# A change to a kernel

A Trainium2 kernel in raw Bass. Each change is traced through the code before it is run; then its result is given, and at the end why.

## The inputs

The reference program's inputs, by name, type and shape:

~~~text
L0_attn_x: float32 [32, 256, 128]
L0_attn_Wq: float32 [128, 128]
L0_attn_bq: float32 [128]
L0_attn_Wk: float32 [128, 128]
L0_attn_bk: float32 [128]
L0_attn_Wv: float32 [128, 128]
L0_attn_bv: float32 [128]
L0_attn_Wo: float32 [128, 128]
L0_attn_bo: float32 [128]
L0_ffn_w1_w: float32 [512, 128]
L0_ffn_w1_s: float32 [512]
L0_ffn_w2_w: float32 [512, 128]
L0_ffn_w2_s: float32 [512]
L0_ffn_h1_w: float32 [512, 512]
L0_ffn_h1_s: float32 [512]
L0_ffn_h2_w: float32 [512, 512]
L0_ffn_h2_s: float32 [512]
L0_ffn_w3_w: float32 [128, 512]
L0_ffn_w3_s: float32 [128]
~~~

## The kernel

This version passes the check below. Parts that the changes do not touch are left out, as marked.

~~~python
from contextlib import ExitStack
import numpy as np
import concourse.bass as bass
from concourse import mybir
F32 = mybir.dt.float32
F32R = mybir.dt.float32r
BF16 = mybir.dt.bfloat16
I32 = mybir.dt.int32
ALU = mybir.AluOpType
ACT = mybir.ActivationFunctionType
AX_X = mybir.AxisListType.X
P = 128
B, T, D = 32, 256, 128
H, HD = 16, 8
FF = 512
KT = FF // P
PAIRS = B // 2
TOK = 2 * T
TT = TOK // P
U, C = 4, 4
BIG = -(2.0 ** 100)
LOWEST = -3.0e38
EPS = 1e-5
Q_PARTS, K_PARTS = "hlh", "hhl"
MAX_FIRST, MAX_STEP = 15, 16
AFTER_S = {
    0: [("gu", 0), ("pv", 1, 3)], 1: [("gu", 1), ("araw", 1), ("ghi", 0)], 2: [("gu", 2), ("atr", 1), ("anorm", 1), ("ghi", 1)],
    3: [("gu", 3), ("ghi", 2)], 4: [("atT", 1), ("ghi", 3), ("table", "gelu")],
    5: [("wo",), ("h", 1, 0)], 6: [("h", 1, 1), ("qx",)], 7: [("h", 1, 2), ("qq",)],
    8: [("h", 1, 3), ("qstack",)], 9: [("qk",), ("kstack",)], 10: [("h", 2, 0), ("mT", 0)],
    11: [("h", 2, 1), ("zt", 1), ("lnstat", 1), ("rstd", 1)], 12: [("h", 2, 2)], 13: [("lnnorm", 1), ("h", 2, 3)],
    14: [("qv",), ("table", "exp")],
}
AFTER_ST = {
    0: [("w3",)], 1: [("mT", 1), ("res2",)], 4: [("zt", 2), ("lnstat", 2)], 5: [("rstd", 2)],
    6: [("x1t",)], 7: [("lnnorm", 2)], 8: [("xload",), ("x1split",)], 11: [("araw", 0)], 13: [("atr", 0), ("anorm", 0)],
    15: [("atT", 0), ("table", "silu")],
}
HP = H // 2
CAST_AT, LO_AT = 10, (1, 2, 4, 5, 6, 7)
def make_schedule():
    steps = []
    for n in range(2 * HP):
        steps.append(("s", n // HP, n % HP))
        if n % HP == HP - 1:
            steps.append(("max", n // HP))
        if n == CAST_AT:
            steps.append(("w_hi",))
        steps += AFTER_S.get(n, [])
    for n in range(2 * HP):
        steps.append(("st", n // HP, n % HP))
        steps.append(("sel", n // HP, n % HP))
        if n % 2 == 1:
            g = n // 2 - 2
            if g >= 0:
                steps.append(("pv", g // U, g % U))
            if g == 2 * U - 3:
                steps.append(("pv", 1, U - 2))
        if n in LO_AT:
            steps.append(("w_lo", LO_AT.index(n)))
        steps += AFTER_ST.get(n, [])
    return steps
SCHEDULE = make_schedule()
STAGE_L = [("pv", 1, 3), ("araw", 1), ("atr", 1), ("anorm", 1), ("atT", 1),
           ("wo",), ("zt", 1), ("lnstat", 1), ("rstd", 1), ("lnnorm", 1), ("x1t",), ("x1split",)]
PAIR_OF_STAGE = {"Q": 1, "A": 0, "L": -1, "F": -2, "X": 2, "T": 0, "W": 0}
def stage_of(s):
    if s in STAGE_L:
        return "L"
    if s[0] in ("qx", "qq", "qstack", "qk", "kstack", "qv"):
        return "Q"
    if s[0] in ("gu", "ghi", "h", "w3", "res2", "zt", "lnstat", "rstd", "lnnorm"):
        return "F"
    return {"xload": "X", "table": "T", "w_hi": "W", "w_lo": "W"}.get(s[0], "A")
F_UNITS = [(n, m) for m in range(KT) for n in ("g", "u")] + [
    ("h", i, m) for i in (1, 2) for m in range(KT)] + [("w3",), ("zt", 2)]
F_BY_ACT = [u for u in F_UNITS if u[0] in "gh"]
ONE_KINDS = ("qx", "qq", "qk", "qv", "mT", "atr", "atT", "wo", "zt", "x1t")
TABLES = [s for s in SCHEDULE if s[0] == "table"]
ONE_UNITS = [s for s in SCHEDULE if s[0] in ONE_KINDS and s != ("zt", 2)]
def build_layer(nc, x, wq, wk, wv, wo, vecs, bv, w1, w2, h1, h2, w3, qrows, krows, out):
    ctx = ExitStack()
    with ctx:
        def sb(name, shape, dt=F32):
            return ctx.enter_context(nc.sbuf_tensor(name, shape, dt))
        def sem(name):
            return ctx.enter_context(nc.semaphore(name))
        class Signal:
            def __init__(self, name, per, unit=1):
                self.sem, self.per, self.unit = sem(name), per, unit
            def wait(self, eng, pair, k=None):
                v = (pair * self.per + (self.per if k is None else k)) * self.unit
                if isinstance(v, int) and v <= 0:
                    return
                eng.wait_ge(self.sem, v)
        wq_sb, wk_sb = sb("wq_sb", [P, D]), sb("wk_sb", [P, D])
        wv_sb, wo_sb = sb("wv_sb", [P, D]), sb("wo_sb", [P, D])
# ... lines 98 to 105 left out
        SPLIT = (("w1", FF), ("w2", FF), ("h1", KT * FF), ("h2", KT * FF), ("w3", KT * D))
        w_hi = {n: sb(n + "_hi", [P, c], F32R) for n, c in SPLIT}
        w_lo = {n: sb(n + "_lo", [P, c], F32R) for n, c in SPLIT}
        lo_max = sb("lo_max", [P, sum(c for _, c in SPLIT) // FF])
# ... lines 110 to 124 left out
        raw = sb("raw", [P, TOK])
# ... lines 126 to 129 left out
        st6 = [sb(f"st6_{i}", [P, TT, 6]) for i in (1, 2)]
        mv = [sb(f"mv{i}", [P, TT, 2]) for i in (1, 2)]
        ve = [sb(f"ve{i}", [P, TT]) for i in (1, 2)]
        rstd = [sb(f"rstd{i}", [P, TT]) for i in (1, 2)]
        x1 = sb("x1", [P, TT, D])
        x1T = [sb(f"x1T{i}", [P, TOK]) for i in range(2)]
        x1hi, x1lo = sb("x1hi", [P, TOK], F32R), sb("x1lo", [P, TOK], F32R)
# ... lines 137 to 140 left out
        o_tok = sb("o_tok", [P, TT, D])
        ps = ctx.enter_context(nc.psum_tensor("ps", [P, 8, TOK], F32))
        SCORE, FB, PVB, ONE = ((0, 1), (2, 3)), (4, 5), 6, 7
        LN_BANK = (ONE, FB[1])
        proj_in = sem("proj_in")
        rows_in = sem("rows_in")
        ffn_in = sem("ffn_in")
# ... lines 148 to 150 left out
        split_hi, split_lo, split_mx = sem("split_hi"), sem("split_lo"), sem("split_mx")
# ... lines 152 to 159 left out
        s_full = Signal("s_full", 2 * HP)
        s_free = Signal("s_free", 2 * HP)
# ... lines 162 to 166 left out
        t_free = Signal("t_free", 2 * HP)
        masked = Signal("masked", 2 * HP)
        pv_done = Signal("pv_done", 8)
        raw_ready = Signal("raw_ready", 2)
        at_full = Signal("at_full", 4)
# ... lines 172 to 176 left out
        f_full = Signal("f_full", 4 * KT)
        f_act = Signal("f_act", len(F_BY_ACT))
        f_dve = Signal("f_dve", KT)
        zT_ready = [Signal(f"zT{i}_ready", 1) for i in (1, 2)]
# ... lines 181 to 184 left out
        ln_part = [Signal(f"ln{i}_part", TT) for i in (1, 2)]
        x1T_ready = Signal("x1T_ready", 1)
        x1hi_ready = Signal("x1hi_ready", 1)
        x1lo_ready = Signal("x1lo_ready", 1)
# ... lines 189 to 193 left out
        one_read = {("qx",): (xT_ready, 1), ("qq",): (qklo_ready, 1), ("qk",): (qklo_ready, 2),
                    ("qv",): (v_ready, 2), ("mT", 0): (mT_ready, 1), ("mT", 1): (mT_ready, 2),
                    ("atr", 0): (attn_ready, 4), ("atr", 1): (attn_ready, 8),
                    ("atT", 0): (attT_ready, 1), ("atT", 1): (attT_ready, 2),
                    ("wo",): (zT_ready[0], 1), ("x1t",): (x1T_ready, 1), ("zt", 1): (ln_part[0], TT)}
        def wait_one(eng, s, t, stages, before):
            uses = [(v, t - 1) for v in ONE_UNITS if stage_of(v) in before]
            uses += [(v, t) for v in ONE_UNITS[:ONE_UNITS.index(s)] if stage_of(v) in stages]
            if uses:
                v, of = uses[-1]
                signal, k = one_read[v]
                signal.wait(eng, of + PAIR_OF_STAGE[stage_of(v)], k)
        def wait_score_banks(eng, n, pair):
            if n < 2:
                t_free.wait(eng, pair - 1, n - 2 + 2 * HP + 1)
            elif n < 2 * HP + 2:
                s_free.wait(eng, pair, n - 1)
            else:
                t_free.wait(eng, pair, n - 2 * HP - 1)
        def wait_f_bank(eng, unit, pair):
            n = F_UNITS.index(unit)
            if n < 2:
                pair = pair - 1
            last = F_UNITS[n - 2]
            if last in F_BY_ACT:
                f_act.wait(eng, pair, F_BY_ACT.index(last) + 1)
            elif last == ("w3",):
                zT_ready[1].wait(eng, pair)
            elif last == ("zt", 2):
                ln_part[1].wait(eng, pair)
            else:
                f_dve.wait(eng, pair, last[1] + 1)
        def first_slot(slot):
            slot(-1, 1, "QX", "")
        def weight_slots(slot):
            slot(0, 0, "AQXW", "QX")
            slot(1, 1, "ALQXW", "AQX")
        def later_slots(eng, slot):
            full = "ALQFX"
            slot(2, 0, full, "ALQX")
            slot(3, 1, full, full)
            for t in range(4, PAIRS - 2):
                slot(t, t % 2, full, full)
            slot(PAIRS - 2, 0, "ALQF", full)
            slot(PAIRS - 1, 1, "ALF", "ALQF")
            slot(PAIRS, 0, "LF", "ALF")
            slot(PAIRS + 1, 1, "F", "LF")
        def steps(t, par, stages):
            for s in SCHEDULE:
                stage = stage_of(s)
                if stage in stages or stage == "T":
                    d = PAIR_OF_STAGE[stage]
                    yield s, t + d, (par + d) % 2
        spare = [b[:] for b in (raw, attT, zT[0], x1T[0])] + [b[:].rearrange("p j d -> p (j d)") for b in (x1, o_tok)] + [
            hf[:, m, :] for m in range(KT)] + [zT[1][:]]
        pieces = [(name, slice(c, c + FF)) for name, cols in SPLIT for c in range(0, cols, FF)]
        staged = [(name, cols, buf) for (name, cols), buf in zip(pieces, spare)]
        assert len(pieces) == len(spare) <= 2 * len(LO_AT)
        steps_passed = {n: sem("passed_" + n) for n in ("sp", "dve", "pool")}
        def carry(eng, name):
            eng.sem_inc(steps_passed[name], 1)
        block = ctx.enter_context(nc.Block())
        @block.sync
        def _(sp):
            def load_x(q):
                sp.dma_start(x_tok[:], x[q]).then_inc(x_loaded.sem, 16)
            load_x(0)
            for dst, src in ((wq_sb, wq), (vec_sb, vecs), (wk_sb, wk), (wv_sb, wv)):
                sp.dma_start(dst[:], src).then_inc(proj_in, 16)
            sp.dma_start(bv_sb[:], bv.broadcast_to([P, D])).then_inc(proj_in, 16)
            for i, src in enumerate((qrows, krows)):
                sp.dma_start(sg[:, i, :], src).then_inc(rows_in, 16)
            sp.wait_ge(rows_done, ROWS_DONE)
            def slot(t, par, stages, before):
                for s, q, p in steps(t, par, stages):
                    kind = s[0]
                    if kind == "xload":
                        q_full.wait(sp, q - 1, 1)
                        carry(sp, "sp")
                        load_x(q)
                    elif kind in ("qstack", "kstack"):
                        w = ("qstack", "kstack").index(kind)
                        stack = (qs, ks)[w][p]
                        t_full.wait(sp, q - 2)
                        carry(sp, "sp")
                        if q == 1 and w == 0:
                            sp.wait_ge(rows1_done, 2 * U)
                            carry(sp, "sp")
                        qklo_ready.wait(sp, q, w + 1)
                        carry(sp, "sp")
                        for part, letter in enumerate((Q_PARTS, K_PARTS)[w]):
                            src = (qk_hi if letter == "h" else qk_lo)[w]
                            sp.dma_start(stack[part::4, :, :].bitcast(F32),
                                         src[:].bitcast(F32)).then_inc(stacked.sem, 16)
                        if w == 0:
                            sp.dma_start(stack[MAX_FIRST::MAX_STEP, :, :].bitcast(F32),
                                         no_max[:].bitcast(F32)).then_inc(stacked.sem, 16)
                    elif kind == "mT":
                        b = s[1]
                        mT_ready.wait(sp, q, b + 1)
                        carry(sp, "sp")
                        sp.dma_start(qs[p][MAX_FIRST::MAX_STEP, :, b * T:(b + 1) * T].bitcast(F32),
                                     mT_sb[:].bitcast(F32)).then_inc(m_sent.sem, 16)
                    elif kind == "lnnorm" and s[1] == 2:
                        ln_part[1].wait(sp, q)
                        carry(sp, "sp")
                        sp.dma_start(out[q], o_tok[:]).then_inc(stored.sem, 16)
# ... lines 301 to 309 left out
        def _(pe):
            def slot_program(split_weights):
# ... lines 312 to 324 left out
                def slot(t, par, stages, before):
                    for s, q, p in steps(t, par, stages):
# ... lines 327 to 334 left out
                        elif kind in ("qq", "qk"):
                            w = ("qq", "qk").index(kind)
                            xT_ready.wait(pe, q)
                            pe.matmul(ps[:, ONE, :], (wq_sb, wk_sb)[w][:], xT[p][:],
                                      start=True, stop=True).then_inc(q_full.sem, 1)
                        elif kind == "qv":
                            for j in range(TT):
                                last = pe.matmul(ps[:, ONE, j * P:(j + 1) * P], xT[p][:, j * P:(j + 1) * P],
                                                 wv_sb[:], start=True, stop=True)
                            last.then_inc(q_full.sem, 1)
                        elif kind == "s":
                            _, b, n = s
                            u, banks = n // 2, SCORE[n % 2]
                            if (b, n) == (0, 0):
                                stacked.wait(pe, q)
                            wait_score_banks(pe, HP * b + n, q)
                            heads = []
                            for e, bank in enumerate(banks):
                                c = 2 * (n % 2) + e
# ... lines 354 to 359 left out
                            for bank, qr, kr in heads:
                                last = pe.matmul(ps[:, bank, T:T + P], qr[:, 0:P], kr[:, 0:P], start=False,
                                                 stop=True, skip_group_check=True)
                            last.then_inc(s_full.sem, 1)
                        elif kind == "mT":
                            b = s[1]
# ... lines 366 to 370 left out
                        elif kind == "st":
                            _, b, n = s
                            u, banks = n // 2, SCORE[n % 2]
                            if n == 0:
                                m_sent.wait(pe, q, b + 1)
                            wait_score_banks(pe, 2 * HP + HP * b + n, q)
                            for e, bank in enumerate(banks):
                                c = 2 * (n % 2) + e
                                qr = qs[p][32 * c:32 * c + 32, u, b * T:(b + 1) * T]
# ... lines 380 to 385 left out
                        elif kind == "pv":
                            _, b, u = s
                            half, odd = u // 2, u % 2
                            masked.wait(pe, q, HP * b + 2 * u + 2)
                            if u == 0:
                                if b == 0:
                                    v_ready.wait(pe, q)
                                raw_ready.wait(pe, q, b)
                            o = half * T
                            for kb in (0, 1):
                                for c in range(C):
                                    acc = ps[32 * c:32 * c + 32, PVB, o + P * kb:o + T]
                                    pr = pt[u][:, c, P:P + T] if kb == 0 else pt[u][:, c, 0:P]
                                    last = pe.matmul(acc, vst[p][:, 2 * b + kb, u, c, :], pr,
                                                     start=(kb == 0 and not odd), stop=(kb == 1 and odd == 1),
                                                     skip_group_check=True)
                            last.then_inc(pv_done.sem, 1)
                        elif kind == "atr":
                            raw_ready.wait(pe, q, s[1] + 1)
                            for j in range(4):
                                last = pe.transpose(ps[:, ONE, j * P:(j + 1) * P], raw[:, j * P:(j + 1) * P],
                                                    ident[:])
                            last.then_inc(at_full.sem, 1)
                        elif kind == "atT":
                            attn_ready.wait(pe, q, 4 * s[1] + 4)
                            for j in range(2):
                                last = pe.transpose(ps[:, ONE, j * P:(j + 1) * P], attn[:, j, :], ident[:])
                            last.then_inc(at_full.sem, 1)
                        elif kind == "wo":
                            if q == 0:
                                pe.wait_ge(ffn_in, 16 * (1 + len(staged)))
                            attT_ready.wait(pe, q)
                            pe.matmul(ps[:, ONE, :], wo_sb[:], attT[:], start=True, stop=True
                                      ).then_inc(l_full.sem, 1)
                        elif kind == "zt":
                            n = s[1] - 1
                            if n:
                                wait_f_bank(pe, s, q)
                            zT_ready[n].wait(pe, q)
                            for j in range(TT):
                                last = pe.transpose(ps[:, LN_BANK[n], j * P:(j + 1) * P],
                                                    zT[n][:, j * P:(j + 1) * P], ident[:])
                            last.then_inc((l_full, e_full)[n].sem, 1)
                        elif kind == "x1t":
                            ln_part[0].wait(pe, q)
                            for j in range(TT):
                                last = pe.transpose(ps[:, ONE, j * P:(j + 1) * P], x1[:, j, :], ident[:])
                            last.then_inc(l_full.sem, 1)
                        elif kind == "gu":
                            m = s[1]
                            for name, unit in (("w1", ("g", m)), ("w2", ("u", m))):
                                wait_f_bank(pe, unit, q)
                                ff_group(ps[:, FB[unit[0] == "u"], :], name, [m * P],
                                         lambda k: x1hi[:], lambda k: x1lo[:],
                                         lambda k: x1hi_ready.wait(pe, q),
                                         lambda k: x1lo_ready.wait(pe, q)).then_inc(f_full.sem, 1)
                        elif kind == "h":
                            _, layer, m = s
                            wait_f_bank(pe, s, q)
                            src = (layer + 1) % 2
                            def wait_hi(k):
                                if m == 0 and layer == 1:
                                    h0hi_ready.wait(pe, q, k + 1)
                                elif m == 0:
                                    hhi_ready.wait(pe, q, k + 1)
                            def wait_lo(k):
                                if m == 0:
                                    hlo_ready.wait(pe, q, KT * (layer - 1) + k + 1)
# ... lines 454 to 480 left out
        def _(act):
# ... lines 482 to 486 left out
            def slot(t, par, stages, before):
                for s, q, p in steps(t, par, stages):
                    kind = s[0]
                    if kind == "qx":
                        q_full.wait(act, q, 1)
                        zT_ready[0].wait(act, q - 2)
                        nc.scalar.copy(xT[p][:], ps[:, ONE, :]).then_inc(xT_ready.sem, 1)
                    elif kind in ("qq", "qk"):
                        w = ("qq", "qk").index(kind)
                        q_full.wait(act, q, 2 + w)
                        stacked.wait(act, q - 1)
                        nc.scalar.activation(qk_hi[w][:], ps[:, ONE, :], ACT.Identity, bias=qk_bias[w]
                                             ).then_inc(qkhi_ready.sem, 1)
                    elif kind == "st":
                        _, b, n = s
                        u, c = n // 2, 2 * (n % 2)
                        first, last = SCORE[n % 2]
                        t_full.wait(act, q, HP * b + n + 1)
                        if c == 0:
                            pv_done.wait(act, q, U * (b - 1) + u + 1)
                        nc.scalar.activation(pt[u][:, c:c + 2, :], ps[:, first:last + 1, 0:3 * P],
                                             ACT.Exp).then_inc(t_free.sem, 1)
                    elif s == ("araw", 1):
                        pv_done.wait(act, q)
                        at_full.wait(act, q, 1)
                        nc.scalar.copy(raw[:], ps[:, PVB, :]).then_inc(raw_ready.sem, 1)
                    elif kind == "table":
                        table_touched.wait(act, t + 1, TABLES.index(s))
                        nc.scalar.activation(table_out[:], table_in[:],
                                             {"silu": ACT.Silu, "gelu": ACT.Gelu, "exp": ACT.Exp}[s[1]]
                                             ).then_inc(table_touched.sem, 1)
                    elif kind == "atT":
                        b = s[1]
                        at_full.wait(act, q, 2 * b + 2)
                        if b == 0:
                            l_full.wait(act, q - 1, 1)
                        nc.scalar.copy(attT[:, b * T:(b + 1) * T], ps[:, ONE, 0:T]
                                       ).then_inc(attT_ready.sem, 1)
                    elif kind == "x1t":
                        l_full.wait(act, q)
                        zT_ready[1].wait(act, q - 2)
                        x1lo_ready.wait(act, q - 2)
                        nc.scalar.copy(x1T[p][:], ps[:, ONE, :]).then_inc(x1T_ready.sem, 1)
                    elif kind == "gu":
                        m = s[1]
                        unit = ("g", m)
                        f_full.wait(act, q, F_UNITS.index(unit) + 1)
                        f_dve.wait(act, q, m - 1)
                        nc.scalar.activation(sg[:, m % 2, :], ps[:, FB[unit[0] == "u"], :], ACT.Silu,
# ... lines 536 to 567 left out
        def _(dve):
# ... lines 569 to 582 left out
            def slot(t, par, stages, before):
                for s, q, p in steps(t, par, stages):
# ... lines 585 to 592 left out
                    elif kind == "qv":
                        q_full.wait(dve, q, 4)
                        pv_done.wait(dve, q - 2)
                        pv = ps[:, ONE, :].rearrange("p (j v e c d) -> p j v e c d", j=TT, v=2, e=2, c=C)
                        bb = bv_sb[:].rearrange("p (j v e c d) -> p j v e c d", j=1, v=2, e=2, c=C)
# ... lines 598 to 602 left out
                                bb[:, :, :, odd].broadcast_to([P, TT, 2, C, HD]),
                                ALU.add).then_inc(v_ready.sem, 1)
                    elif kind == "s":
                        _, b, n = s
                        u, c = n // 2, 2 * (n % 2)
                        first, last = SCORE[n % 2]
                        s_full.wait(dve, q, HP * b + n + 1)
                        if n == 0:
                            m_step.wait(dve, q, 2 * b)
                        carry(dve, "dve")
                        for e, bank in enumerate((first, last)):
                            for it, cols, mask in ((1, slice(0, T), causal[:]), (0, slice(T, T + P), causal[:, P:T])):
                                part = nc.vector.tensor_tensor_reduce(
                                    ps[:, bank, cols], ps[:, bank, cols], mask, 1.0, LOWEST,
                                    ALU.add, ALU.max, m32[:, it, c + e, u:u + 1])
                        part.then_inc(s_free.sem, 1)
                    elif kind == "max":
                        b = s[1]
                        s_free.wait(dve, q, HP * (b + 1))
                        mT_full.wait(dve, q, b)
                        nc.vector.tensor_scalar(mhl[:, :, :, 0].bitcast(F32R), m32[:], -1.0, None,
# ... lines 624 to 630 left out
                    elif kind == "mT":
                        b = s[1]
                        mT_full.wait(dve, q, b + 1)
                        m_sent.wait(dve, q, b)
                        nc.vector.tensor_copy(mT_sb[:], ps[0:32, ONE, 0:T]).then_inc(mT_ready.sem, 1)
                    elif s == ("araw", 0):
                        pv_done.wait(dve, q, 4)
                        at_full.wait(dve, q - 1, 3)
                        nc.vector.tensor_copy(raw[:], ps[:, PVB, :]).then_inc(raw_ready.sem, 1)
                    elif kind == "anorm":
                        b = s[1]
                        at_full.wait(dve, q, 2 * b + 1)
                        rv = ps[:, ONE, :].rearrange("p (a c e k) -> p a c e k", a=4, c=C, e=2)
                        nc.vector.reciprocal(rec[:], rv[:, :, :, :, HD]).then_inc(rec_ready.sem, 1)
                        rec_ready.wait(dve, q, b + 1)
                        for half in range(2):
# ... lines 647 to 654 left out
                    elif kind == "wo":
                        l_full.wait(dve, q, 1)
                        l_full.wait(dve, q - 1, 2)
                        nc.vector.scalar_tensor_tensor(
                            out=zT[0][:], in0=ps[:, ONE, :], scalar=vec_sb[:, 2:3],
                            in1=xT[p][:], op0=ALU.add, op1=ALU.add).then_inc(zT_ready[0].sem, 1)
                    elif kind == "lnstat":
                        n = s[1] - 1
                        (l_full, e_full)[n].wait(dve, q, 2)
                        ln_part[n].wait(dve, q - 1)
                        for j in range(TT):
                            nc.vector.bn_stats(st6[n][:, j, :], ps[:, LN_BANK[n], j * P:(j + 1) * P]
                                               ).then_inc(ln_stats[n].sem, 1)
                        for j in range(TT):
                            if j == 0:
                                ln_stats[n].wait(dve, q)
                                carry(dve, "dve")
                            nc.vector.bn_aggr(mv[n][:, j, :], st6[n][:, j, :]).then_inc(ln_mv[n].sem, 1)
                    elif kind == "lnnorm":
                        n = s[1] - 1
# ... lines 675 to 679 left out
                        dst = o_tok if n else x1
                        for j in range(TT):
                            nc.vector.tensor_scalar(
                                dst[:, j, :], ps[:, LN_BANK[n], j * P:(j + 1) * P], mv[n][:, j, 0:1],
                                rstd[n][:, j:j + 1], ALU.subtract, ALU.mult).then_inc(ln_part[n].sem, 1)
                    elif kind == "x1split":
                        x1T_ready.wait(dve, q)
                        f_full.wait(dve, q - 1, 2 * KT)
                        nc.vector.tensor_copy(x1hi[:], x1T[p][:]).then_inc(x1hi_ready.sem, 1)
                        x1hi_ready.wait(dve, q)
                        nc.vector.tensor_tensor(x1lo[:], x1T[p][:], x1hi[:].bitcast(F32),
                                                ALU.subtract).then_inc(x1lo_ready.sem, 1)
                    elif kind == "gu":
                        m = s[1]
                        unit = ("u", m)
                        f_full.wait(dve, q, F_UNITS.index(unit) + 1)
                        f_act.wait(dve, q, F_BY_ACT.index(("g", m)) + 1)
                        hlo_ready.wait(dve, q, m - 3)
                        nc.vector.scalar_tensor_tensor(
                            out=hf[:, m % 4, :], in0=ps[:, FB[unit[0] == "u"], :],
                            scalar=vec_sb[:, 4 + KT + m:5 + KT + m], in1=sg[:, m % 2, :],
                            op0=ALU.mult, op1=ALU.mult).then_inc(f_dve.sem, 1)
                    elif kind == "w_lo" and t * len(LO_AT) + s[1] < len(staged):
                        n = t * len(LO_AT) + s[1]
                        name, cols, buf = staged[n]
                        dve.wait_ge(split_hi, n + 1)
                        nc.vector.tensor_tensor(w_lo[name][:, cols], buf, w_hi[name][:, cols].bitcast(F32),
                                                ALU.subtract).then_inc(split_lo, 1)
                        dve.wait_ge(split_lo, n + 1)
                        nc.vector.tensor_reduce(lo_max[:, n:n + 1], w_lo[name][:, cols].bitcast(F32), AX_X,
                                                ALU.max, apply_absolute_value=True).then_inc(split_mx, 1)
                    elif kind == "res2":
                        e_full.wait(dve, q, 1)
                        e_full.wait(dve, q - 1, 2)
                        nc.vector.scalar_tensor_tensor(
                            out=zT[1][:], in0=ps[:, FB[0], :], scalar=vec_sb[:, 3:4],
                            in1=x1T[p][:], op0=ALU.mult, op1=ALU.add).then_inc(zT_ready[1].sem, 1)
            first_slot(slot)
            weight_slots(slot)
            dve.wait_ge(split_mx, len(staged))
            nc.vector.tensor_reduce(lo_all[:], lo_max[:], AX_X, ALU.max).then_inc(lo_summed, 1)
            dve.wait_ge(lo_product, 1)
            nc.vector.tensor_copy(lo_flag[:], ps[0:1, ONE, 0:1]).then_inc(flag_ready, 1)
            later_slots(dve, slot)
        @block.gpsimd
        def _(pool):
            nc.gpsimd.memset(ident[:], 0.0).then_inc(pool_const, 1)
            nc.gpsimd.memset(causal[:], 0.0).then_inc(pool_const, 1)
            nc.gpsimd.memset(neg_half[:], -0.5).then_inc(pool_const, 1)
            nc.gpsimd.memset(ones_col[:], 1.0).then_inc(pool_const, 1)
            nc.gpsimd.memset(table_in[:], 0.0).then_inc(pool_const, 1)
            pool.wait_ge(pool_const, 5)
            nc.gpsimd.affine_select(out=ident[:], in_=ident[:], compare_op=ALU.not_equal, fill=1.0, base=0,
                                    pattern=[[-1, P]], channel_multiplier=1).then_inc(pool_const, 1)
# ... lines 734 to 737 left out
            def slot(t, par, stages, before):
                for s, q, p in steps(t, par, stages):
                    kind = s[0]
                    if kind == "sel":
                        _, b, n = s
                        u, c = n // 2, 2 * (n % 2)
                        t_free.wait(pool, q, HP * b + n + 1)
                        carry(pool, "pool")
                        diag = pt[u][:, c:c + 2, 0:2 * P]
                        nc.gpsimd.affine_select(out=diag, in_=diag, compare_op=ALU.is_ge, fill=0.0, base=0,
                                                pattern=[[0, 2], [0, 2], [1, P]],
                                                channel_multiplier=-1).then_inc(masked.sem, 1)
                    elif kind == "rstd":
                        n = s[1] - 1
                        ln_mv[n].wait(pool, q)
                        carry(pool, "pool")
                        nc.gpsimd.tensor_scalar(ve[n][:], mv[n][:, :, 1], EPS, None, ALU.add
                                                ).then_inc(ln_ve[n].sem, 1)
                        ln_ve[n].wait(pool, q)
                        nc.gpsimd.tensor_tensor(rstd[n][:], ve[n][:], neg_half[:], ALU.pow
                                                ).then_inc(ln_rstd[n].sem, 1)
                    elif kind in ("gu", "h"):
                        layer, m = (0, s[1]) if kind == "gu" else (s[1], s[2])
                        n = layer * KT + m
                        if layer:
                            hhi_ready.wait(pool, q, n - KT + 1)
                        else:
                            h0hi_ready.wait(pool, q, m + 1)
                        nc.gpsimd.tensor_tensor(h_lo[layer % 2][:, m, :], hf[:, n % 4, :],
                                                h_hi[layer % 2][:, m, :].bitcast(F32),
                                                ALU.subtract).then_inc(hlo_ready.sem, 1)
            first_slot(slot)
            weight_slots(slot)
            later_slots(pool, slot)
PROJ_LOADS = 5
POOL_CONSTS = 7
ROWS_DONE = 1 + 2 * U
def stack_rows():
    pos = np.tile(np.arange(T), 2).astype(np.float32)
    q = np.zeros((C, 32, TOK), np.float32)
    k = np.zeros((C, 32, TOK), np.float32)
    q[:, 3], k[:, 3] = 1.0, pos
    q[:, 7], k[:, 7] = -pos, 1.0
    for row, edge in ((11, 64), (19, 192)):
        q[:, row], k[:, row] = np.where(pos < edge, BIG, 0.0), (pos >= edge)
    k[:, MAX_FIRST::MAX_STEP] = 1.0
    return q.reshape(P, TOK), k.reshape(P, TOK)
def kernel(**inputs):
# ... lines 786 to 790 left out
    def tiles(w):
        o, i = w.shape
        return w.T.reshape(i // P, P, o).transpose(1, 0, 2).reshape(P, -1)
# ... lines 794 to 809 left out
    for name, v in arrays.items():
        feed[f"in_{name}"] = np.ascontiguousarray(v)
        args.append(nc.dram_tensor(f"in_{name}", v.shape, _mybir.dt.from_np(v.dtype), kind="ExternalInput").ap())
    out = nc.dram_tensor("out_0", (PAIRS, P, TT, D), F32, kind="ExternalOutput").ap()
# ... lines 814 to 818 left out
~~~

## The check

Each version is built for the chip and then run in the instruction-level simulator with its race detector on. The run must end, and the outputs must be finite and agree with the reference within bounds. A version can fail by a data race, a semaphore race, a deadlock, NaN or inf, wrong values, a read of memory that it has not written, or a refusal by the build. The simulator fills memory that was never written with NaN and refuses most reads of bytes that still belong to an earlier tile.

## Change 1, to the kernel above

~~~diff
--- before.py
+++ after.py
@@ -23,61 +23,63 @@
 EPS = 1e-5
 Q_PARTS, K_PARTS = "hlh", "hhl"
 MAX_FIRST, MAX_STEP = 15, 16
-AFTER_S = {
-    0: [("gu", 0), ("pv", 1, 3)], 1: [("gu", 1), ("araw", 1), ("ghi", 0)], 2: [("gu", 2), ("atr", 1), ("anorm", 1), ("ghi", 1)],
-    3: [("gu", 3), ("ghi", 2)], 4: [("atT", 1), ("ghi", 3), ("table", "gelu")],
-    5: [("wo",), ("h", 1, 0)], 6: [("h", 1, 1), ("qx",)], 7: [("h", 1, 2), ("qq",)],
-    8: [("h", 1, 3), ("qstack",)], 9: [("qk",), ("kstack",)], 10: [("h", 2, 0), ("mT", 0)],
-    11: [("h", 2, 1), ("zt", 1), ("lnstat", 1), ("rstd", 1)], 12: [("h", 2, 2)], 13: [("lnnorm", 1), ("h", 2, 3)],
-    14: [("qv",), ("table", "exp")],
+HP = H // 2
+BESIDE = {3: 0, 4: 1, 6: 3, 7: 2, 9: 4, 10: 5, 12: 7, 13: 6}
+ORDER = (tuple(BESIDE.values()), tuple(range(HP)))
+def max_step(b, i):
+    return ("s", b, ORDER[b][i], i)
+FIRST_HALF = [
+    max_step(1, 0), ("gu", 0), ("pv", 1, 3), ("araw", 1),
+    ("gu", 1), ("ghi", 0), ("mT", 0),
+    max_step(1, 1), ("gu", 2), ("ghi", 1), ("atr", 1), ("anorm", 1),
+    ("gu", 3), ("ghi", 2), max_step(1, 2), ("atT", 1), ("ghi", 3), ("table", "gelu"),
+    ("wo",), ("h", 1, 0), ("w_hi",),
+    max_step(1, 3), ("h", 1, 1), ("qx",),
+    ("h", 1, 2), max_step(1, 4), ("qq",), ("qstack",),
+    ("h", 1, 3), ("qk",), ("kstack",), max_step(1, 5), ("zt", 1), ("lnstat", 1), ("rstd", 1), ("qv",),
+    ("h", 2, 0), ("w_lo",), max_step(1, 6), ("h", 2, 1), ("lnnorm", 1), max_step(1, 7), ("h", 2, 2), ("max", 1),
+    ("h", 2, 3), ("table", "exp"),
+]
+AFTER_ST = {
+    1: [("w3",)], 2: [("mT", 1), ("res2",)], 4: [("zt", 2), ("lnstat", 2)], 5: [("rstd", 2)], 7: [("lnnorm", 2)],
+    8: [("xload",), ("x1t",), ("x1split",)], 10: [("w_mx",)], 11: [("araw", 0)], 13: [("atr", 0), ("anorm", 0)],
+    14: [("max", 0)], 15: [("atT", 0), ("table", "silu")],
 }
-AFTER_ST = {
-    0: [("w3",)], 1: [("mT", 1), ("res2",)], 4: [("zt", 2), ("lnstat", 2)], 5: [("rstd", 2)],
-    6: [("x1t",)], 7: [("lnnorm", 2)], 8: [("xload",), ("x1split",)], 11: [("araw", 0)], 13: [("atr", 0), ("anorm", 0)],
-    15: [("atT", 0), ("table", "silu")],
-}
-HP = H // 2
-CAST_AT, LO_AT = 10, (1, 2, 4, 5, 6, 7)
 def make_schedule():
-    steps = []
-    for n in range(2 * HP):
-        steps.append(("s", n // HP, n % HP))
-        if n % HP == HP - 1:
-            steps.append(("max", n // HP))
-        if n == CAST_AT:
-            steps.append(("w_hi",))
-        steps += AFTER_S.get(n, [])
+    steps = list(FIRST_HALF)
     for n in range(2 * HP):
         steps.append(("st", n // HP, n % HP))
         steps.append(("sel", n // HP, n % HP))
+        if n in BESIDE:
+            steps.append(max_step(0, list(BESIDE).index(n)))
         if n % 2 == 1:
             g = n // 2 - 2
             if g >= 0:
                 steps.append(("pv", g // U, g % U))
             if g == 2 * U - 3:
                 steps.append(("pv", 1, U - 2))
-        if n in LO_AT:
-            steps.append(("w_lo", LO_AT.index(n)))
         steps += AFTER_ST.get(n, [])
     return steps
 SCHEDULE = make_schedule()
 STAGE_L = [("pv", 1, 3), ("araw", 1), ("atr", 1), ("anorm", 1), ("atT", 1),
            ("wo",), ("zt", 1), ("lnstat", 1), ("rstd", 1), ("lnnorm", 1), ("x1t",), ("x1split",)]
-PAIR_OF_STAGE = {"Q": 1, "A": 0, "L": -1, "F": -2, "X": 2, "T": 0, "W": 0}
+PAIR_OF_STAGE = {"Q": 1, "B": 1, "A": 0, "L": -1, "F": -2, "X": 2, "T": 0, "W": 0}
 def stage_of(s):
     if s in STAGE_L:
         return "L"
+    if s[:2] in (("s", 0), ("max", 0)):
+        return "B"
     if s[0] in ("qx", "qq", "qstack", "qk", "kstack", "qv"):
         return "Q"
     if s[0] in ("gu", "ghi", "h", "w3", "res2", "zt", "lnstat", "rstd", "lnnorm"):
         return "F"
-    return {"xload": "X", "table": "T", "w_hi": "W", "w_lo": "W"}.get(s[0], "A")
+    return {"xload": "X", "table": "T", "w_hi": "W", "w_lo": "W", "w_mx": "W"}.get(s[0], "A")
 F_UNITS = [(n, m) for m in range(KT) for n in ("g", "u")] + [
-    ("h", i, m) for i in (1, 2) for m in range(KT)] + [("w3",), ("zt", 2)]
+    ("h", i, m) for i in (1, 2) for m in range(KT)] + [("w3",)]
 F_BY_ACT = [u for u in F_UNITS if u[0] in "gh"]
 ONE_KINDS = ("qx", "qq", "qk", "qv", "mT", "atr", "atT", "wo", "zt", "x1t")
 TABLES = [s for s in SCHEDULE if s[0] == "table"]
-ONE_UNITS = [s for s in SCHEDULE if s[0] in ONE_KINDS and s != ("zt", 2)]
+ONE_UNITS = [s for s in SCHEDULE if s[0] in ONE_KINDS]
 def build_layer(nc, x, wq, wk, wv, wo, vecs, bv, w1, w2, h1, h2, w3, qrows, krows, out):
     ctx = ExitStack()
     with ctx:
@@ -141,7 +143,6 @@
         o_tok = sb("o_tok", [P, TT, D])
         ps = ctx.enter_context(nc.psum_tensor("ps", [P, 8, TOK], F32))
         SCORE, FB, PVB, ONE = ((0, 1), (2, 3)), (4, 5), 6, 7
-        LN_BANK = (ONE, FB[1])
         proj_in = sem("proj_in")
         rows_in = sem("rows_in")
         ffn_in = sem("ffn_in")
@@ -195,7 +196,7 @@
                     ("qv",): (v_ready, 2), ("mT", 0): (mT_ready, 1), ("mT", 1): (mT_ready, 2),
                     ("atr", 0): (attn_ready, 4), ("atr", 1): (attn_ready, 8),
                     ("atT", 0): (attT_ready, 1), ("atT", 1): (attT_ready, 2),
-                    ("wo",): (zT_ready[0], 1), ("x1t",): (x1T_ready, 1), ("zt", 1): (ln_part[0], TT)}
+                    ("wo",): (zT_ready[0], 1), ("x1t",): (x1T_ready, 1), ("zt", 1): (ln_part[0], TT), ("zt", 2): (ln_part[1], TT)}
         def wait_one(eng, s, t, stages, before):
             uses = [(v, t - 1) for v in ONE_UNITS if stage_of(v) in before]
             uses += [(v, t) for v in ONE_UNITS[:ONE_UNITS.index(s)] if stage_of(v) in stages]
@@ -203,38 +204,48 @@
                 v, of = uses[-1]
                 signal, k = one_read[v]
                 signal.wait(eng, of + PAIR_OF_STAGE[stage_of(v)], k)
-        def wait_score_banks(eng, n, pair):
+        def max_banks(b, n):
+            return SCORE[n % 2] if b else FB
+        def wait_max_banks(eng, b, i, pair):
+            if b and i < 2:
+                t_free.wait(eng, pair - 1, 2 * HP - 1 + i)
+            elif b:
+                s_free.wait(eng, pair, HP + i - 1)
+            elif i == 0:
+                zT_ready[1].wait(eng, pair - 3)
+                f_act.wait(eng, pair - 3)
+            else:
+                s_free.wait(eng, pair, i)
+        def wait_t_banks(eng, n, pair):
             if n < 2:
-                t_free.wait(eng, pair - 1, n - 2 + 2 * HP + 1)
-            elif n < 2 * HP + 2:
-                s_free.wait(eng, pair, n - 1)
+                s_free.wait(eng, pair, 2 * HP - 1 + n)
             else:
-                t_free.wait(eng, pair, n - 2 * HP - 1)
+                t_free.wait(eng, pair, n - 1)
         def wait_f_bank(eng, unit, pair):
             n = F_UNITS.index(unit)
-            if n < 2:
-                pair = pair - 1
-            last = F_UNITS[n - 2]
-            if last in F_BY_ACT:
+            last = F_UNITS[n - 2] if n >= 2 else None
+            if last is None and pair + 2 < PAIRS:
+                s_free.wait(eng, pair + 2, HP)
+            elif last is None and n == 0:
+                zT_ready[1].wait(eng, pair - 1)
+            elif last is None:
+                f_act.wait(eng, pair - 1)
+            elif last in F_BY_ACT:
                 f_act.wait(eng, pair, F_BY_ACT.index(last) + 1)
-            elif last == ("w3",):
-                zT_ready[1].wait(eng, pair)
-            elif last == ("zt", 2):
-                ln_part[1].wait(eng, pair)
             else:
                 f_dve.wait(eng, pair, last[1] + 1)
         def first_slot(slot):
-            slot(-1, 1, "QX", "")
+            slot(-1, 1, "QXB", "")
         def weight_slots(slot):
-            slot(0, 0, "AQXW", "QX")
-            slot(1, 1, "ALQXW", "AQX")
+            slot(0, 0, "AQXBW", "QX")
+            slot(1, 1, "ALQXBW", "AQX")
         def later_slots(eng, slot):
-            full = "ALQFX"
+            full = "ALQFXB"
             slot(2, 0, full, "ALQX")
             slot(3, 1, full, full)
             for t in range(4, PAIRS - 2):
                 slot(t, t % 2, full, full)
-            slot(PAIRS - 2, 0, "ALQF", full)
+            slot(PAIRS - 2, 0, "ALQFB", full)
             slot(PAIRS - 1, 1, "ALF", "ALQF")
             slot(PAIRS, 0, "LF", "ALF")
             slot(PAIRS + 1, 1, "F", "LF")
@@ -248,7 +259,8 @@
             hf[:, m, :] for m in range(KT)] + [zT[1][:]]
         pieces = [(name, slice(c, c + FF)) for name, cols in SPLIT for c in range(0, cols, FF)]
         staged = [(name, cols, buf) for (name, cols), buf in zip(pieces, spare)]
-        assert len(pieces) == len(spare) <= 2 * len(LO_AT)
+        assert len(pieces) == len(spare)
+        part_of_slot = (slice(0, 6), slice(6, len(pieces)))
         steps_passed = {n: sem("passed_" + n) for n in ("sp", "dve", "pool")}
         def carry(eng, name):
             eng.sem_inc(steps_passed[name], 1)
@@ -343,11 +355,11 @@
                                                  wv_sb[:], start=True, stop=True)
                             last.then_inc(q_full.sem, 1)
                         elif kind == "s":
-                            _, b, n = s
-                            u, banks = n // 2, SCORE[n % 2]
-                            if (b, n) == (0, 0):
+                            _, b, n, i = s
+                            u, banks = n // 2, max_banks(b, n)
+                            if (b, i) == (0, 0):
                                 stacked.wait(pe, q)
-                            wait_score_banks(pe, HP * b + n, q)
+                            wait_max_banks(pe, b, i, q)
                             heads = []
                             for e, bank in enumerate(banks):
                                 c = 2 * (n % 2) + e
@@ -373,7 +385,7 @@
                             u, banks = n // 2, SCORE[n % 2]
                             if n == 0:
                                 m_sent.wait(pe, q, b + 1)
-                            wait_score_banks(pe, 2 * HP + HP * b + n, q)
+                            wait_t_banks(pe, HP * b + n, q)
                             for e, bank in enumerate(banks):
                                 c = 2 * (n % 2) + e
                                 qr = qs[p][32 * c:32 * c + 32, u, b * T:(b + 1) * T]
@@ -419,11 +431,9 @@
                                       ).then_inc(l_full.sem, 1)
                         elif kind == "zt":
                             n = s[1] - 1
-                            if n:
-                                wait_f_bank(pe, s, q)
                             zT_ready[n].wait(pe, q)
                             for j in range(TT):
-                                last = pe.transpose(ps[:, LN_BANK[n], j * P:(j + 1) * P],
+                                last = pe.transpose(ps[:, ONE, j * P:(j + 1) * P],
                                                     zT[n][:, j * P:(j + 1) * P], ident[:])
                             last.then_inc((l_full, e_full)[n].sem, 1)
                         elif kind == "x1t":
@@ -506,9 +516,10 @@
                             pv_done.wait(act, q, U * (b - 1) + u + 1)
                         nc.scalar.activation(pt[u][:, c:c + 2, :], ps[:, first:last + 1, 0:3 * P],
                                              ACT.Exp).then_inc(t_free.sem, 1)
-                    elif s == ("araw", 1):
-                        pv_done.wait(act, q)
-                        at_full.wait(act, q, 1)
+                    elif kind == "araw":
+                        b = s[1]
+                        pv_done.wait(act, q, U * (b + 1))
+                        at_full.wait(act, q, 1) if b else at_full.wait(act, q - 1, 3)
                         nc.scalar.copy(raw[:], ps[:, PVB, :]).then_inc(raw_ready.sem, 1)
                     elif kind == "table":
                         table_touched.wait(act, t + 1, TABLES.index(s))
@@ -603,14 +614,13 @@
                                 bb[:, :, :, odd].broadcast_to([P, TT, 2, C, HD]),
                                 ALU.add).then_inc(v_ready.sem, 1)
                     elif kind == "s":
-                        _, b, n = s
+                        _, b, n, i = s
                         u, c = n // 2, 2 * (n % 2)
-                        first, last = SCORE[n % 2]
-                        s_full.wait(dve, q, HP * b + n + 1)
-                        if n == 0:
+                        s_full.wait(dve, q, HP * b + i + 1)
+                        if i == 0:
                             m_step.wait(dve, q, 2 * b)
                         carry(dve, "dve")
-                        for e, bank in enumerate((first, last)):
+                        for e, bank in enumerate(max_banks(b, n)):
                             for it, cols, mask in ((1, slice(0, T), causal[:]), (0, slice(T, T + P), causal[:, P:T])):
                                 part = nc.vector.tensor_tensor_reduce(
                                     ps[:, bank, cols], ps[:, bank, cols], mask, 1.0, LOWEST,
@@ -633,10 +643,6 @@
                         mT_full.wait(dve, q, b + 1)
                         m_sent.wait(dve, q, b)
                         nc.vector.tensor_copy(mT_sb[:], ps[0:32, ONE, 0:T]).then_inc(mT_ready.sem, 1)
-                    elif s == ("araw", 0):
-                        pv_done.wait(dve, q, 4)
-                        at_full.wait(dve, q - 1, 3)
-                        nc.vector.tensor_copy(raw[:], ps[:, PVB, :]).then_inc(raw_ready.sem, 1)
                     elif kind == "anorm":
                         b = s[1]
                         at_full.wait(dve, q, 2 * b + 1)
@@ -663,7 +669,7 @@
                         (l_full, e_full)[n].wait(dve, q, 2)
                         ln_part[n].wait(dve, q - 1)
                         for j in range(TT):
-                            nc.vector.bn_stats(st6[n][:, j, :], ps[:, LN_BANK[n], j * P:(j + 1) * P]
+                            nc.vector.bn_stats(st6[n][:, j, :], ps[:, ONE, j * P:(j + 1) * P]
                                                ).then_inc(ln_stats[n].sem, 1)
                         for j in range(TT):
                             if j == 0:
@@ -680,15 +686,12 @@
                         dst = o_tok if n else x1
                         for j in range(TT):
                             nc.vector.tensor_scalar(
-                                dst[:, j, :], ps[:, LN_BANK[n], j * P:(j + 1) * P], mv[n][:, j, 0:1],
+                                dst[:, j, :], ps[:, ONE, j * P:(j + 1) * P], mv[n][:, j, 0:1],
                                 rstd[n][:, j:j + 1], ALU.subtract, ALU.mult).then_inc(ln_part[n].sem, 1)
                     elif kind == "x1split":
                         x1T_ready.wait(dve, q)
                         f_full.wait(dve, q - 1, 2 * KT)
                         nc.vector.tensor_copy(x1hi[:], x1T[p][:]).then_inc(x1hi_ready.sem, 1)
-                        x1hi_ready.wait(dve, q)
-                        nc.vector.tensor_tensor(x1lo[:], x1T[p][:], x1hi[:].bitcast(F32),
-                                                ALU.subtract).then_inc(x1lo_ready.sem, 1)
                     elif kind == "gu":
                         m = s[1]
                         unit = ("u", m)
@@ -699,15 +702,12 @@
                             out=hf[:, m % 4, :], in0=ps[:, FB[unit[0] == "u"], :],
                             scalar=vec_sb[:, 4 + KT + m:5 + KT + m], in1=sg[:, m % 2, :],
                             op0=ALU.mult, op1=ALU.mult).then_inc(f_dve.sem, 1)
-                    elif kind == "w_lo" and t * len(LO_AT) + s[1] < len(staged):
-                        n = t * len(LO_AT) + s[1]
-                        name, cols, buf = staged[n]
-                        dve.wait_ge(split_hi, n + 1)
-                        nc.vector.tensor_tensor(w_lo[name][:, cols], buf, w_hi[name][:, cols].bitcast(F32),
-                                                ALU.subtract).then_inc(split_lo, 1)
-                        dve.wait_ge(split_lo, n + 1)
-                        nc.vector.tensor_reduce(lo_max[:, n:n + 1], w_lo[name][:, cols].bitcast(F32), AX_X,
-                                                ALU.max, apply_absolute_value=True).then_inc(split_mx, 1)
+                    elif kind == "w_mx":
+                        for n in range(len(staged))[part_of_slot[t]]:
+                            name, cols, _ = staged[n]
+                            dve.wait_ge(split_lo, n + 1)
+                            nc.vector.tensor_reduce(lo_max[:, n:n + 1], w_lo[name][:, cols].bitcast(F32), AX_X,
+                                                    ALU.max, apply_absolute_value=True).then_inc(split_mx, 1)
                     elif kind == "res2":
                         e_full.wait(dve, q, 1)
                         e_full.wait(dve, q - 1, 2)
@@ -756,6 +756,17 @@
                         ln_ve[n].wait(pool, q)
                         nc.gpsimd.tensor_tensor(rstd[n][:], ve[n][:], neg_half[:], ALU.pow
                                                 ).then_inc(ln_rstd[n].sem, 1)
+                    elif kind == "x1split":
+                        x1hi_ready.wait(pool, q)
+                        f_full.wait(pool, q - 1, 2 * KT)
+                        nc.gpsimd.tensor_tensor(x1lo[:], x1T[p][:], x1hi[:].bitcast(F32),
+                                                ALU.subtract).then_inc(x1lo_ready.sem, 1)
+                    elif kind == "w_lo":
+                        for n in range(len(staged))[part_of_slot[t]]:
+                            name, cols, buf = staged[n]
+                            pool.wait_ge(split_hi, n + 1)
+                            nc.gpsimd.tensor_tensor(w_lo[name][:, cols], buf, w_hi[name][:, cols].bitcast(F32),
+                                                    ALU.subtract).then_inc(split_lo, 1)
                     elif kind in ("gu", "h"):
                         layer, m = (0, s[1]) if kind == "gu" else (s[1], s[2])
                         n = layer * KT + m
~~~

### Trace

1. Diff hunks in order.
 - The schedule becomes FIRST_HALF plus a second half. `s` gains an index i. Block 0's max steps go into the second half, one pair ahead (new stage B). `mT` 0, `qv`, `x1t`, `max` and `w_lo` move, and `w_mx` is new.
 - F_UNITS loses ("zt", 2) and ONE_UNITS gains it. LN_BANK goes, so both layer norms use bank 7 (ONE).
 - `one_read` gains ("zt", 2): ln_part[1].
 - Block 0's max scores move to FB (banks 4, 5), with new bank waits wait_max_banks, wait_t_banks and wait_f_bank.
 - Slot stage strings gain B, and part_of_slot is new.
 - PE `s`, `st` and `zt`: new bank waits. ACT takes `araw` 0 from DVE.
 - DVE `s` takes i and max_banks. DVE loses x1lo and w_lo to Pool and gains `w_mx`.

2. Do block 1's max steps and the transposed scores order their use of banks 0 to 3? At b=1, i=0 (banks 0, 1) the wait is `t_free.wait(eng, pair - 1, 15)`. The last earlier user is the st with overall index 14, which makes the count 15. At i=1 it is 16. A middle step, i=4, waits for s_free 8+3 = 11, which is the end of step i=2 (8+2+1). At i=7 it waits for 14, the end of i=5. For st n=0, `s_free` 15 is step i=6 of block 1, the last on banks 0, 1; for n=1 it is 16. For n=15, t_free 14 is index 13. The counts match.

3. Do block 0's max steps clash with the feed-forward in banks 4, 5? In slot t they serve pair t+1, while F serves pair t-2 = (t+1)-3. At i=0 PE waits for zT_ready[1] of pair-3, after res2 has read w3's result, and for all 12 f_act of pair-3, the last reading h(2,3). At i>0 `s_free.wait(pair, i)` demands step i-1, which used the same two banks. In the other direction g0 and u0 of F pair t-2 wait for s_free(t, 8): 16t+8, all of block 0 in slot t-1. In slot PAIRS, pair+2 = PAIRS, so the waits are zT_ready[1] and f_act of pair-1, and slot PAIRS-1 has no B stage. That closes. In slots -1 to 1 pair-3 is negative and no F has run.

4. Is the stack ready for block 0 in slot t? `qstack` and `kstack` of pair t+1 are in the first half, and the first B step stands after st 3. `if (b, i) == (0, 0): stacked.wait(pe, q)` covers it, in slot -1 as well. ORDER[0] = (0, 1, 3, 2, 4, 5, 7, 6) names every n once, so every m32 column is written. `m_step.wait(dve, q, 0)` holds back the m32 writes until the previous pair's max steps are done. `mT` 0 sends its maximum only into columns 0:T of qs, and block 1's max steps read T:2T, so sending early does not hurt them.

5. `araw` 0 on ACT waits for pv_done 4 and `at_full.wait(act, q - 1, 3)`, the same counts as the removed DVE block. For b=1, U*(b+1) = 8 and at_full 1 repeat the old values. Readers of raw still go by raw_ready.

6. x1lo on Pool waits for x1hi_ready, which follows DVE's x1T_ready wait, and for f_full 8 of the previous pair, so the old x1lo readers are done. Its operands are all SBUF, legal for Pool. `w_lo` takes pieces 0 to 5 in slot 0 and 6 to 10 in slot 1, 11 in all (1+1+4+4+1). Each waits for split_hi n+1. The `w_hi` body is left out, but the old DVE code also took six per slot. `w_mx` waits for split_lo n+1, and split_mx still reaches 11.

7. Bank 7 in its new order. ONE_UNITS by schedule is mT 0, atr 1, atT 1, wo, qx, qq, qk, zt 1, qv, mT 1, zt 2, x1t, atr 0, atT 0. Each new use must follow the last read of the one before. For zt 1 the last read is not lnstat but lnnorm 1, since `dst[:, j, :], ps[:, ONE, ...]` reads the bank again; `one_read` says the same: `("zt", 1): (ln_part[0], TT)`. Question: where does lnnorm 1 stand relative to qv?

8. FIRST_HALF reads `max_step(1, 5), ("zt", 1), ("lnstat", 1), ("rstd", 1), ("qv",),`, then h(2,0), w_lo, max_step(1,6), h(2,1), and only then `("lnnorm", 1)`. In the passing version lnnorm 1 came after step 13 and qv after step 14. The two have changed places.

9. Slot 1, stages "ALQXBW", is the first with both L and Q. L is pair 0 and Q is pair 2.
 - PE: zt 1 of pair 0 fills bank 7. At qv, `wait_one` takes `uses[-1]`. ONE_UNITS before qv with stages in "ALQXBW" ends in zt 1 (stage L), so the wait is ln_part[0].wait(pe, 1 - 1, TT). TT = 4, so PE needs ln_part[0] >= 4.
 - DVE: after lnstat 1 the next applicable step of its one program is qv of pair 2: `q_full.wait(dve, q, 4)`. The fourth q_full increment of pair 2 comes from the PE qv matmuls.
 - ln_part[0] is raised only by lnnorm, which stands after qv in DVE's program.
 DVE waits for PE's qv; PE's qv waits for DVE's lnnorm. No other engine raises either semaphore.

10. Could an earlier value satisfy one side? ln_part[0] is 0 before the first lnnorm 1, which belongs to pair 0. q_full's first three increments of pair 2 come from qx, qq and qk, and each needs its own matmul. Neither can pass early. Slots -1 and 0 hold no L, so there the unit before qv is qk, read by `qklo_ready`, and they get through.

11. The call of wait_one stands in PE lines left out (327 to 334), so its exact condition is unseen. Its table has entries keyed for every unit of ONE, qv included, and the PE branches for qx, qq and qv carry no other printed guard for bank 7. Were qv not guarded, its matmuls would overwrite bank 7 before lnnorm 1 reads it, and that would fail too, as lost statistics input or a race. The guarded reading is the natural one.

12. Other places, briefly. zt 2 has lnstat 2 and lnnorm 2 before the next ONE user on DVE: lnnorm 2 is listed after st 7 and x1t after st 8, so that order has no cycle. mT 1 stands before zt 2, and DVE copies it before lnstat 2. `mT` 0 needs max 0 from the previous slot, which is issued after st 14. The only inversion is qv against lnnorm 1.

13. Weighing. The cycle of steps 8 to 10 is met in slot 1 on every schedule, since both engines run their programs in order. Nothing found before it fails. Forecast: PE and DVE stop for ever in slot 1, PE at qv and DVE at its qv wait.

Verdict before the run: it deadlocks (chance of passing: 4 in 100).

### Result

The version deadlocked.

~~~text
DeadlockException: Deadlock detected!
simulate(): machine quiescent with 37 timeline(s) still parked — deadlock:
  core 0 I-132: parked on SemWait { wait: SyncWait { sync_type: semaphore, id: 126, ant_name: Some("mT_ready"), wait_mode: sem_ge_imm, wait_value: Some(4), wait_reg: None }, receive_overhead_ns: 0 }
  core 0 I-15100: parked on SemWait { wait: SyncWait { sync_type: semaphore, id: 128, ant_name: Some("t_full"), wait_mode: sem_ge_imm, wait_value: Some(17), wait_reg: None }, receive_overhead_ns: 4 }
  core 0 I-17426: parked on SemWait { wait: SyncWait { sync_type: semaphore, id: 116, ant_name: Some("q_full"), wait_mode: sem_ge_imm, wait_value: Some(12), wait_reg: None }, receive_overhead_ns: 11 }
  core 0 I-20446: parked on SemWait { wait: SyncWait { sync_type: semaphore, id: 129, ant_name: Some("t_free"), wait_mode: sem_ge_imm, wait_value: Some(17), wait_reg: None }, receive_overhead_ns: 8 }
  core 0 I-898: parked on SemWait { wait: SyncWait { sync_type: semaphore, id: 152, ant_name: Some("ln1_part"), wait_mode: sem_ge_imm, wait_value: Some(4), wait_reg: None }, receive_overhead_ns: 29 }
[cut]
~~~

## Trying a fix

Steps 8 to 10 found it. `I-898` on `ln1_part` 4 is PE's qv guard after pair 0's zt 1. `I-17426` on `q_full` 12 = 2*4+4 is DVE's qv of pair 2. The list must put lnnorm 1 before qv.

~~~diff
--- before.py
+++ after.py
@@ -37,6 +37,6 @@
     max_step(1, 3), ("h", 1, 1), ("qx",),
     ("h", 1, 2), max_step(1, 4), ("qq",), ("qstack",),
-    ("h", 1, 3), ("qk",), ("kstack",), max_step(1, 5), ("zt", 1), ("lnstat", 1), ("rstd", 1), ("qv",),
-    ("h", 2, 0), ("w_lo",), max_step(1, 6), ("h", 2, 1), ("lnnorm", 1), max_step(1, 7), ("h", 2, 2), ("max", 1),
+    ("h", 1, 3), ("qk",), ("kstack",), max_step(1, 5), ("zt", 1), ("lnstat", 1), ("rstd", 1),
+    ("h", 2, 0), ("w_lo",), max_step(1, 6), ("h", 2, 1), ("lnnorm", 1), ("qv",), max_step(1, 7), ("h", 2, 2), ("max", 1),
     ("h", 2, 3), ("table", "exp"),
 ]
~~~

DVE now issues lnnorm 1 before it waits for qv, so `ln1_part` reaches 4 and PE can fill bank 7. ONE_UNITS keeps its order, no count changes, and qv still precedes mT 1 and the first pv of its own pair. The risk is a second fault after slot 1, hidden so far, chiefly a race in the work moved to Pool or ACT, or in left-out lines. The printed waits recount cleanly, so passing is likely. Chance of passing: 80 in 100.

The patched version passed the check.

The pass confirms that with `lnnorm` 1 ahead of `qv` every slot ends, and the check finds no second fault; the patched version was not run on a chip. The patch cures the fault and keeps the change, but `qv` loses its place beside `h` (2, 0) and `max_step(1, 6)`. "The list must put lnnorm 1 before qv" is too strong: by the printed waits, `qv` before `zt` 1 also breaks the cycle.

## Why change 1 failed

The rule comes from the code: where a unit waits for another's last read, the engine that does that read must not first wait for the unit. Before the change `lnnorm` 1 followed step 13 and `qv` step 14, so DVE finished reading bank ONE before it waited for `qv`. A chip would hang as well, since the debugging page of the Trainium skill names unsatisfiable semaphore waits as a cause of hangs.

The trace in hindsight. The forecast was right. Steps 8 and 9 decided it: the swapped order of `qv` and `lnnorm` 1, then the two waits. One remark in step 11 is false, without effect on the forecast: it says that PE's `qq` branch has no other printed guard for bank 7, but `xT_ready.wait(pe, q)` there waits for ACT's read of `qx`'s result in that bank. PE's `qx` branch is not printed at all. The recounts hold: `ln_part[0]` 4 for pair 0, and the score-bank counts 15, 16, 11 and 14 of step 2.

Step 11 rested on left-out lines, namely where `wait_one` is called. The wait parked on `ln1_part` 4 settles that `qv` is guarded, taken together with `q_full` 12 and `t_full` 17: PE's `x1t` of pair 0 waits for the same value, but PE reaches it only after `qv` and the first `st` of pair 1. Steps 4 and 6 also touched unseen bodies, the `w_hi` step and the columns that block 1's max steps read. The deadlocked run did not settle them; the patched version keeps those lines and passed.

To carry over. When a change reorders a schedule that several engines share, list the users of each shared PSUM bank or buffer in the new order. For each, check that the engine doing the previous user's last read reaches that read before any wait that needs the next user, directly or through another engine.
